# A change to a kernel

A Trainium2 kernel in raw Bass. Each change is traced through the code before it is run; then its result is given, and at the end why.

## The inputs

The reference program's inputs, by name, type and shape:

~~~text
L0_attn_x: float32 [2, 2048, 256]
L0_attn_Wq1: float32 [256, 256]
L0_attn_Wq2: float32 [256, 256]
L0_attn_Wk1: float32 [256, 256]
L0_attn_Wk2: float32 [256, 256]
L0_attn_Wv: float32 [256, 512]
L0_attn_Wo: float32 [512, 256]
L0_attn_lq1: float32 [16, 16]
L0_attn_lk1: float32 [16, 16]
L0_attn_lq2: float32 [16, 16]
L0_attn_lk2: float32 [16, 16]
L0_ffn_w1_w: float32 [1024, 256]
L0_ffn_w1_s: float32 [1024]
L0_ffn_w2_w: float32 [1024, 256]
L0_ffn_w2_s: float32 [1024]
L0_ffn_h1_w: float32 [1024, 1024]
L0_ffn_h1_s: float32 [1024]
L0_ffn_h2_w: float32 [1024, 1024]
L0_ffn_h2_s: float32 [1024]
L0_ffn_w3_w: float32 [256, 1024]
L0_ffn_w3_s: float32 [256]
~~~

## The kernel

This version passes the check below. Parts that the changes do not touch are left out, as marked.

~~~python
import math
from contextlib import ExitStack
import concourse.bass as bass
from concourse import mybir
F32 = mybir.dt.float32
F32R = mybir.dt.float32r
BF16 = mybir.dt.bfloat16
I32 = mybir.dt.int32
ACT = mybir.ActivationFunctionType
ALU = mybir.AluOpType
AXIS = mybir.AxisListType
BATCH, SEQ, EMBED = 2, 2048, 256
HEADS, HEAD_DIM = 16, 16
VALUE_DIM = 2 * HEAD_DIM
HIDDEN = 1024
TOKENS = BATCH * SEQ
PARTS = 128
TILE = 512
SUBS = TILE // PARTS
TILES = TOKENS // TILE
BLOCKS = TOKENS // PARTS
EC = EMBED // PARTS
HC = HIDDEN // PARTS
VC = HEADS * VALUE_DIM // PARTS
KEY_BLOCKS = SEQ // PARTS
QUERY_TILES = SEQ // TILE
SCALE = 1.0 / math.sqrt(HEAD_DIM)
LAM_INIT = 0.8 - 0.6 * math.exp(-0.3 * (12 - 1))
LN_EPS = 1e-5
LOWEST = -3.0e38
PARTS_KEPT = 2
SCORE_ROWS = 3 * HEAD_DIM
SHIFT_ROWS = 2
STACK_ROWS = SCORE_ROWS + SHIFT_ROWS
HALF_ROWS = 64
ONES_ROW = 32
# ... lines 37 to 44 left out
def ffn_views(whole):
    views = {name: whole[:, a:b, :] for name, (a, b) in FFN_CHUNKS.items()}
    views["w3t"] = views["w3t"].rearrange("p a (c e) -> p (a c) e", e=EMBED)
    return views
def layer_kernel(nc, x, xt, wqk, wv, wo, lq1, lk1, lq2, lk2, ffn, scales, s3, out):
    qk_raw = nc.dram_tensor("qk_raw", (2, EMBED, 2, TOKENS), F32, kind="Internal").ap()
    values = nc.dram_tensor("values", (HEADS, PARTS, BLOCKS, VALUE_DIM), F32, kind="Internal").ap()
    shift = nc.dram_tensor("shift", (SHIFT_ROWS, HEADS, 2, TOKENS), F32, kind="Internal").ap()
    ones = nc.dram_tensor("ones", (HALF_ROWS - SCORE_ROWS, TOKENS), F32, kind="Internal").ap()
    diffs = nc.dram_tensor("diffs", (BLOCKS, PARTS, HEADS, VALUE_DIM), F32, kind="Internal").ap()
    with ExitStack() as ctx:
        def sb(name, shape, dt=F32):
            return ctx.enter_context(nc.sbuf_tensor(name, shape, dt))
        keep = dict(
            scales=sb("scales", [PARTS, 4, HC]), counts=sb("counts", [PARTS, 2 * CHUNKS]), wide_col=sb("wide_col", [PARTS, 2]),
            s3=sb("s3", [PARTS, EMBED]),
            ident=sb("ident", [PARTS, PARTS]), neg_lam=sb("neg_lam", [PARTS, HEADS]),
            bound=sb("bound", [PARTS, 2]), exact=sb("exact", [PARTS, 1], I32), wide=sb("wide", [PARTS, 1], I32),
            low_rows=sb("low_rows", [PARTS, 2]), shift_row=sb("shift_row", [PARTS, 1]), safe_row=sb("safe_row", [PARTS, 1]),
# ... lines 64 to 68 left out
        sems, finish_credits = finish_sems(finish)
        max_sems, max_credits = maximum_sems(finish)
        attn_sems, attn_credits = attention_sems(finish)
# ... lines 72 to 88 stand in the diff
    def __enter__(self):
        return self
    def __exit__(self, *a):
        return self.ctx.__exit__(*a)
    def sb(self, name, shape, dt=F32):
        return self.ctx.enter_context(self.nc.sbuf_tensor(f"{self.phase}_{name}", shape, dt))
    def twins(self, name, shape):
        with self.nc.sbuf_tensor(f"{self.phase}_{name}_raw", shape, F32) as raw:
            pass
        return raw, self.sb(name, shape, F32R)
    def ps(self, name, shape):
        return self.ctx.enter_context(self.nc.psum_tensor(f"{self.phase}_{name}", shape, F32))
    def sem(self, name):
        return self.ctx.enter_context(self.nc.semaphore(f"{self.phase}_{name}"))
    def block(self):
        return self.ctx.enter_context(self.nc.Block())
def give_credits(eng, credits):
    for sem, n in credits:
        eng.sem_inc(sem, n)
def project_phase(nc, keep, rounded, heads, xt_in, wqk_in, wv_in, lam_in, ffn, ffn_s, qk_raw, values, shift, ones, later_credits):
    scales, s3 = ffn_s
    M_TILES = len(KINDS) * EC
    BANKS = 4
    COPIES = 6
    STAGES = 2
    PASSES = [(0, 0), (1, 0), (0, 1)]
    LAST = TILES - 1
    q0, k0, v0, spare = heads["q_raw"][0], heads["k_raw"][0], heads["v"][0], heads["spare"]
# ... lines 117 to 128 left out
        xt = [[room.sb(f"xt{u}_high", [PARTS, EC, TILE], F32R), low] for u, (_, low) in enumerate(xt_twins)]
# ... lines 130 to 135 left out
        ident = keep["ident"]
# ... lines 137 to 142 left out
        x_loaded = [room.sem(f"x_loaded{u}") for u in range(2)]
        w_loaded = [room.sem(f"w_loaded{n}") for n in range(STAGES)]
# ... lines 145 to 159 left out
        xt_high = room.sem("xt_high")
        xt_ready = room.sem("xt_ready")
        w_rounded = room.sem("w_rounded")
        compared = room.sem("compared")
# ... lines 164 to 171 left out
        cut_high = room.sem("cut_high")
        cut_done = room.sem("cut_done")
# ... lines 174 to 188 left out
            def load_x(t):
                sp.dma_start(xt_raw[t % 2][:, :, :].rearrange("p c n -> p (c n)"), xt_in[t]).then_inc(x_loaded[t % 2], 16)
# ... lines 191 to 414 left out
    for which, stack in enumerate((q, k)):
# ... lines 416 to 422 left out
    heads = dict(
        q_raw=[], q=[], k_raw=[], k=[], v=[],
        spare=room.sb("spare", [PARTS, 2, PIECE], F32R),
    )
# ... lines 427 to 431 left out
        raw, stack = room.twins(f"{name}{u}", [PARTS, TOKENS])
# ... lines 433 to 442 left out
MAX_STORES = 2 * 16
def maximum_sems(room):
    sems = {name: room.sem(f"max_{name}") for name in
            ("const_done", "loaded", "halved", "scored", "bank_free", "reduced", "row_ready", "transposed", "cut", "stored", "first_loaded")}
    credits = [(sems["bank_free"], MAX_BANKS), (sems["scored"], 1), (sems["cut"], MAX_CUTS), (sems["stored"], MAX_STORES), (sems["transposed"], 1)]
    return sems, credits
def maximum_phase(nc, keep, sems, heads, qk_raw, shift, ones):
    CHUNKS = MAX_CHUNKS
    NCH = len(CHUNKS)
    BANKS = MAX_BANKS
    CUTS = MAX_CUTS
    STORES = MAX_STORES
# ... lines 455 to 457 left out
    const_done, loaded, halved, scored, bank_free, reduced, row_ready, transposed, cut, stored, first_loaded = (
        sems[name] for name in ("const_done", "loaded", "halved", "scored", "bank_free", "reduced", "row_ready", "transposed", "cut", "stored", "first_loaded"))
    with Room(nc, "max") as room:
# ... lines 461 to 519 left out
                        nc.tensor.transpose(t_ps[:, :], row_max[:, :], keep["ident"][:, :]).then_inc(transposed, 1)
        @block.vector
        def _(dve):
            exact = dve.value_load(keep["exact"][0:1, 0:1])
            with dve.If(exact != 0):
                nc.vector.memset(chunk_max[:, :, :, :], LOWEST).then_inc(reduced, 1)
                dve.wait_ge(reduced, 1)
                with dve.Fori(0, HEADS) as h:
# ... lines 528 to 537 left out
                    for b in range(BATCH):
# ... lines 539 to 548 left out
                        nc.vector.tensor_scalar(neg[:, :], t_ps[:, :], -1.0, None, ALU.mult).then_inc(cut, 1)
                        dve.wait_ge(cut, CUTS * n + CUTS + 1)
                        nc.vector.tensor_copy(neg_parts[:, 0, :], neg[:, :]).then_inc(cut, 1)
# ... lines 552 to 566 stand in the diff
    for t in range(QUERY_TILES):
        order = [(j,) for j in range(SUBS * t + 1)]
# ... lines 569 to 571 left out
    END = [max(k for k, (t, _) in enumerate(STEPS) if t == tile) for tile in range(QUERY_TILES)]
# ... lines 573 to 575 left out
    NU = len(UNITS)
# ... lines 577 to 580 left out
    NS = len(STEPS)
    NT = QUERY_TILES
    SLOTS = 3
    D = VALUE_DIM
    VEC = 5
    LAST = HEADS - 1
# ... lines 587 to 596 left out
    with Room(nc, "attn") as room:
# ... lines 598 to 600 left out
        probs = [room.sb(f"probs{n}", [PARTS, BATCH, 2, TILE]) for n in range(PROBS)]
        sums_sb = room.sb("sums_sb", [PARTS, TILE])
        raw = room.sb("raw", [PARTS, SUBS * BATCH, 2, D])
# ... lines 604 to 609 stand in the diff
         shift_ready, shift_added, cut_high, cut_done, w_loaded, w_rounded, compared, wide_ready, wide_reduced, stacks_loaded, values_loaded) = (sems[name] for name in (
# ... lines 611 to 617 stand in the diff
        EARLY_CUTS = CUTS // BATCH
        HALVES = 2 * (CHUNKS - EARLY_CHUNKS)
        def half_chunk(n):
            k, half = divmod(n, 2)
            return EARLY_CHUNKS + k, bass.ts(half, PIECE)
        block = room.block()
        def all_heads(head):
            for h in range(HEADS):
                head(h, h % 2, h // 2, h == 0, h == LAST)
# ... lines 627 to 634 stand in the diff
                    sp.dma_start(v_sb[1 - u][:, :, :], values[h + 1]).then_inc(values_loaded[1 - u], 16)
                for n in (2 * h, 2 * h + 1):
                    if n < HALVES:
# ... lines 638 to 640 left out
                        sp.dma_start(stage, ffn[k, :, cols]).then_inc(w_loaded, 16)
                sp.wait_ge(diff_ready, NT * h + NT)
                for b in range(BATCH):
# ... lines 644 to 650 stand in the diff
                for k in range(NS):
                    if not CORNERS[k]:
                        continue
                    pool.wait_ge(exp_done, NU * h + LAST_UNIT[k] + 1)
                    pool.sem_inc(mask_begun, 1)
                    for place in CORNERS[k]:
# ... lines 657 to 665 stand in the diff
                for n, (k, batches) in enumerate(UNITS):
                    start = laid(k)[0][3]
                    width = TILE - start
# ... lines 669 to 675 left out
        def _(pe):
# ... lines 677 to 698 left out
            def weigh(h, u, k):
                t, blocks = STEPS[k]
                sums = sums_ps[t % 2]
                pe.wait_ge(exp_done, NU * h + LAST_UNIT[k] + 1)
                if CORNERS[k]:
# ... lines 704 to 709 stand in the diff
                            c = 2 * b + s
                            last = nc.tensor.matmul(sums[c * D:(c + 1) * D, off:TILE], v_sb[u][:, b * KEY_BLOCKS + j, :], probs[k % PROBS][:, b, s, place:place + width],
                                                    start=(j == 0), stop=(k == END[t] and j == blocks[-1]))
                last.then_inc(probs_free, 1)
            def turn(h, t):
                pe.wait_ge(sums_copied, NT * h + t + 1)
# ... lines 716 to 721 stand in the diff
                        return
                    h, u, k = h - 1, 1 - u, k + NS
                weigh(h, u, k)
                if k - TURN_LAG in END:
# ... lines 726 to 731 stand in the diff
                        if step == k:
# ... lines 733 to 740 left out
        def _(dve):
# ... lines 742 to 751 left out
            def cut_stacks(h, u, b):
                dmas = STACK_DMAS + (2 if b == 0 else 0)
                dve.wait_ge(stacks_loaded[u][b], 16 * dmas * ((h + 1) // 2))
                for i in range(b * EARLY_CUTS, (b + 1) * EARLY_CUTS):
                    name, piece = CUT_ORDER[i]
                    low_rows = keep["query_rows"][:, 0:1] if name == "q" else keep["low_rows"][:, 1:2]
                    cut_piece(nc, dve, heads[f"{name}_raw"][u][:, bass.ts(piece, PIECE)], heads[name][u][:, bass.ts(piece, PIECE)], spare[:, 0, :], low_rows, cut_high, TAIL + CUTS * (h - 1) + i, cut_done)
# ... lines 759 to 765 left out
            def sum_counts():
                dve.wait_ge(compared, HALVES)
                nc.vector.tensor_reduce(keep["wide_col"][:, 0:1], keep["counts"][:, 0:EARLY_CHUNKS + HALVES], AXIS.X, ALU.add).then_inc(wide_ready, 1)
# ... lines 769 to 782 stand in the diff
                dve.wait_ge(sums_bank_free, 2 + n + 1)
                nc.vector.reciprocal(recip[:, :, :], raw[:, :, :, D - 1]).then_inc(vec, 1)
                dve.wait_ge(vec, v0 + 1)
                nc.vector.tensor_tensor(sums[:, :, 0:D - 1], sums[:, :, 0:D - 1],
                                        recip[:, :, :].rearrange("p k s -> p (k s)").unsqueeze(2).to_broadcast([PARTS, 2 * SUBS * BATCH, D - 1]), ALU.mult).then_inc(vec, 1)
                dve.wait_ge(vec, v0 + 2)
                dve.wait_ge(stored, STORES * h + STORES)
                nc.vector.scalar_tensor_tensor(rows[:, :, 0:D - 1], raw[:, :, 1, 0:D - 1], keep["neg_lam"][:, bass.ts(h, 1)], raw[:, :, 0, 0:D - 1], ALU.mult, ALU.add).then_inc(vec, 1)
                dve.wait_ge(vec, v0 + 3)
                nc.vector.tensor_reduce(total[:, :], rows[:, :, 0:D - 1], AXIS.X, ALU.add).then_inc(vec, 1)
                dve.wait_ge(vec, v0 + 4)
# ... lines 794 to 799 stand in the diff
                          keep["low_rows"][:, i:i + 1], cut_high, i, cut_done)
# ... lines 801 to 823 stand in the diff
        block = room.block()
# ... lines 825 to 831 left out
def finish_sems(room):
    wo_loaded = room.sem("wo_loaded")
    heads_loaded = room.sem("heads_loaded")
    x_loaded = [room.sem(f"x_loaded{u}") for u in range(2)]
    squared = room.sem("squared")
    summed = room.sem("summed")
    head_vec = room.sem("head_vec")
    head_var_ready = room.sem("head_var_ready")
    head_root_ready = room.sem("head_root_ready")
    normed_ready = room.sem("normed_ready")
# ... lines 842 to 849 stand in the diff
    norm_sems = {which: dict(
        vec=room.sem(f"{which}_vec"), aggr_begun=room.sem(f"{which}_aggr_begun"), var_ready=room.sem(f"{which}_var_ready"),
        root_ready=room.sem(f"{which}_root_ready"), ready=room.sem(f"{which}_ready"),
    ) for which in ("mid", "y")}
    mid_turned = room.sem("mid_turned")
    xt_high = room.sem("xt_high")
    xt_ready = room.sem("xt_ready")
    up_projected = room.sem("up_projected")
    gate_ready = room.sem("gate_ready")
    gated = room.sem("gated")
# ... lines 860 to 866 left out
    y_free = room.sem("y_free")
# ... lines 868 to 876 stand in the diff
    D = VALUE_DIM
    HALF = SUBS // 2
    CUTS = 2 if split else 1
# ... lines 880 to 910 stand in the diff
        hid_ready = hid_low if split else gelu_done
        block = room.block()
        LAST = TILES - 1
        def all_tiles(eng, begin, tile, end):
            wide = eng.value_load(keep["wide"][0:1, 0:1])
# ... lines 916 to 924 stand in the diff
        def _(sp):
            def load_heads(n):
                sp.dma_start(heads_sb[:, :, :], d_v[n]).then_inc(heads_loaded, 16)
            def load_x(n, u):
                sp.dma_start(mid[u][:, :, :], x_v[n]).then_inc(x_loaded[u], 16)
            def store(t):
# ... lines 931 to 939 stand in the diff
                    sp.wait_ge(normed_turned, SUBS * t + SUBS)
                    load_heads(t + 1)
                if prior:
                    if more:
                        sp.wait_ge(y_added, SUBS * t)
                        load_x(t + 1, 1 - u)
                    store(t - 1)
# ... lines 947 to 952 stand in the diff
            def squares(n):
                pool.wait_ge(heads_loaded, 16 * n + 16)
# ... lines 955 to 958 left out
            def tile(t, u, r, prior, more):
                if more:
                    squares(t + 1)
            all_tiles(pool, lambda: None, tile, lambda: None)
        @block.tensor
        def _(pe):
            ident = keep["ident"]
            def turn_heads(n, s):
                pe.wait_ge(normed_ready, SUBS * n + s + 1)
                if s == 0:
                    pe.wait_ge(xt_ready, EC * n + EC)
                if s >= 2:
                    pe.wait_ge(normed_cut, SUBS * n + s - 1)
                for c in range(VC):
                    last = nc.tensor.transpose(turn_ps[s % 2][:, c * PARTS:(c + 1) * PARTS], heads_sb[:, s, c * PARTS:(c + 1) * PARTS], ident[:, :])
                last.then_inc(normed_turned, 1)
            def project(n, s):
                pe.wait_ge(normed_cut, SUBS * n + s + 1)
                if s == 0:
                    pe.wait_ge(y_free, SUBS * n + SUBS)
                for c in range(VC):
                    for k, (a, b) in enumerate(PASSES):
                        last = nc.tensor.matmul(y_ps[s // HALF][:, s % HALF, :], normed_t[a][:, c * PARTS:(c + 1) * PARTS], wo_p[b][:, c, :],
                                                start=(c == 0 and k == 0), stop=(c == VC - 1 and k == len(PASSES) - 1))
                last.then_inc(projected, 1)
            def turn_mid(n, u):
                pe.wait_ge(norm_sems["mid"]["ready"], SUBS * n + SUBS)
                for c in range(EC):
                    for s in range(SUBS):
# ... lines 988 to 997 stand in the diff
                    if s > 0:
                        project(0, s - 1)
# ... lines 1000 to 1048 left out
        def _(act):
# ... lines 1050 to 1053 left out
                act.wait_ge(norm_sems[which]["var_ready"], n + 1)
                nc.scalar.activation(norm_bufs[which]["root"][:, :], norm_bufs[which]["var"][:, :], ACT.Sqrt).then_inc(norm_sems[which]["root_ready"], 1)
# ... lines 1056 to 1060 left out
            def high_xt(n):
                for c in range(EC):
# ... lines 1063 to 1075 stand in the diff
                norm_root_of("mid", 0)
                high_xt(0)
# ... lines 1078 to 1117 left out
        def _(dve):
# ... lines 1119 to 1140 left out
            def low_heads(n, s):
                dve.wait_ge(normed_copied, SUBS * n + s + 1)
                nc.vector.tensor_tensor(normed_t[1][:, :], turn_ps[s % 2][:, :], normed_t[0][:, :].bitcast(F32), ALU.subtract).then_inc(normed_low, 1)
# ... lines 1144 to 1147 left out
                    nc.vector.bn_stats(bufs["stats"][:, s, :], rows[:, s, :]).then_inc(sems["vec"], 1)
                dve.wait_ge(sems["vec"], v0 + SUBS)
                dve.sem_inc(sems["aggr_begun"], 1)
                for s in range(SUBS):
                    nc.vector.bn_aggr(bufs["mean_var"][:, s, :], bufs["stats"][:, s, :]).then_inc(sems["vec"], 1)
                dve.wait_ge(sems["vec"], v0 + 2 * SUBS)
                nc.vector.tensor_scalar(bufs["var"][:, :], bufs["mean_var"][:, :, 1], LN_EPS, None, ALU.add).then_inc(sems["var_ready"], 1)
# ... lines 1155 to 1158 left out
                dve.wait_ge(sems["root_ready"], n + 1)
                nc.vector.reciprocal(quotient[:, :], root[:, :]).then_inc(sems["vec"], 1)
                dve.wait_ge(sems["vec"], v0 + 1)
                nc.vector.tensor_tensor(quotient[:, :], quotient[:, :], bufs["var"][:, :], ALU.mult).then_inc(sems["vec"], 1)
                dve.wait_ge(sems["vec"], v0 + 2)
                nc.vector.tensor_tensor(quotient[:, :], quotient[:, :], root[:, :], ALU.add).then_inc(sems["vec"], 1)
                dve.wait_ge(sems["vec"], v0 + 3)
                nc.vector.tensor_scalar(quotient[:, :], quotient[:, :], 0.5, None, ALU.mult).then_inc(sems["vec"], 1)
                dve.wait_ge(sems["vec"], v0 + 4)
                nc.vector.reciprocal(bufs["rstd"][:, :], quotient[:, :]).then_inc(sems["vec"], 1)
                dve.wait_ge(sems["vec"], v0 + 5)
                for s in range(SUBS):
                    nc.vector.tensor_scalar(rows[:, s, :], rows[:, s, :], bufs["mean_var"][:, s, 0:1], bufs["rstd"][:, s:s + 1],
                                            ALU.subtract, ALU.mult).then_inc(sems["ready"], 1)
# ... lines 1173 to 1181 left out
            def low_xt(n):
                for c in range(EC):
                    dve.wait_ge(xt_high, EC * n + c + 1)
                    nc.vector.tensor_tensor(xt[1][:, c, :], turn_ps[c][:, :], xt[0][:, c, :].bitcast(F32), ALU.subtract).then_inc(xt_ready, 1)
            def y_stats(t):
# ... lines 1187 to 1206 stand in the diff
                    if m < HC:
                        dve.wait_ge(gate_ready, n + 1)
# ... lines 1209 to 1286 left out
~~~

## The check

Each version is built for the chip and then run in the instruction-level simulator with its race detector on. The run must end, and the outputs must be finite and agree with the reference within bounds. A version can fail by a data race, a semaphore race, a deadlock, NaN or inf, wrong values, a read of memory that it has not written, or a refusal by the build. The simulator fills memory that was never written with NaN and refuses most reads of bytes that still belong to an earlier tile.

## Change 1, to the kernel above

~~~diff
--- before.py
+++ after.py
@@ -72,17 +72,18 @@
         with ExitStack() as weights:
             whole = weights.enter_context(nc.sbuf_tensor("ffn_r", [PARTS, CHUNKS, CHUNK], F32R))
             rounded = ffn_views(whole)
+            early = early_buffers(nc)
             with Room(nc, "heads") as room:
                 heads = first_head_buffers(room)
                 project_phase(nc, keep, whole, heads, xt, wqk, wv, (lq1, lk1, lq2, lk2), ffn, (scales, s3),
                               qk_raw, values, shift, ones, finish_credits + max_credits + attn_credits)
                 more_head_buffers(room, heads)
                 maximum_phase(nc, keep, max_sems, heads, qk_raw, shift, ones)
-                attention_phase(nc, keep, attn_sems, heads, qk_raw, shift, ones, values, ffn, whole, diffs)
-            finish_phase(nc, keep, sems, "split", True, rounded, x, wo, diffs, out)
+                attention_phase(nc, keep, attn_sems, heads, early, qk_raw, shift, ones, values, ffn, whole, x, wo, diffs)
+            finish_phase(nc, keep, sems, "split", True, rounded, early, attn_sems["stored"], x, wo, diffs, out)
         whole_w = sb("ffn_f", [PARTS, CHUNKS, CHUNK])
         load_weights_phase(nc, keep, ffn, whole_w)
-        finish_phase(nc, keep, sems, "full", False, ffn_views(whole_w), x, wo, diffs, out)
+        finish_phase(nc, keep, sems, "full", False, ffn_views(whole_w), None, attn_sems["stored"], x, wo, diffs, out)
 class Room:
     def __init__(self, nc, phase):
         self.nc, self.phase, self.ctx = nc, phase, ExitStack()
@@ -552,15 +553,38 @@
                         dve.wait_ge(cut, CUTS * n + CUTS + 2)
                         nc.vector.tensor_tensor(neg_parts[:, 1, :], neg[:, :], neg_parts[:, 0, :].bitcast(F32), ALU.subtract).then_inc(cut, 1)
 PROBS = 4
+EARLY_PASSES = [(0, 0), (1, 0), (0, 1)]
+EARLY_COLUMNS = 8448
+def early_buffers(nc):
+    with Room(nc, "early") as room:
+        def split(name, shape):
+            return [room.sb(f"{name}{k}", shape, F32R) for k in range(2)]
+        early = dict(normed_t=split("normed_t", [PARTS, VC * PARTS]), heads=room.sb("heads", [PARTS, SUBS, HEADS * VALUE_DIM]),
+                     mid=room.sb("mid", [PARTS, SUBS, EMBED]), xt=split("xt", [PARTS, EC, TILE]))
+        early["wo_raw"], low = room.twins("wo_low", [PARTS, VC, EMBED])
+        early["wo"] = [room.sb("wo_high", [PARTS, VC, EMBED], F32R), low]
+        for name in ("head_root", "head_quotient", "head_rstd"):
+            early[name] = room.sb(name, [PARTS, SUBS * HEADS])
+        early["norm"] = norm_buffers(room, "mid")
+    return early
+def norm_buffers(room, which):
+    return dict(
+        stats=room.sb(f"{which}_stats", [PARTS, SUBS, 6]), mean_var=room.sb(f"{which}_mean_var", [PARTS, SUBS, 2]),
+        var=room.sb(f"{which}_var", [PARTS, SUBS]), root=room.sb(f"{which}_root", [PARTS, SUBS]),
+        quotient=room.sb(f"{which}_quotient", [PARTS, SUBS]), rstd=room.sb(f"{which}_rstd", [PARTS, SUBS]),
+    )
 def attention_sems(room):
     sems = {name: room.sem(f"attn_{name}") for name in
             ("scored", "exp_done", "mask_begun", "masked", "probs_free", "sums_copied", "turned", "sums_bank_free", "vec", "diff_ready", "stored",
-             "shift_ready", "shift_added", "cut_high", "cut_done", "w_loaded", "w_rounded", "compared", "wide_ready", "wide_reduced")}
+             "shift_ready", "shift_added", "cut_high", "cut_done", "w_loaded", "w_rounded", "compared", "wide_ready", "wide_reduced",
+             "head_squared", "head_summed", "x_in", "wo_in", "heads_in", "heads_whole", "early_wo_high", "early_wo_low", "early_var_ready", "early_root_ready",
+             "early_vec", "early_normed", "early_turned", "early_high", "early_low", "early_projected", "early_added", "early_mid_vec", "early_mid_var_ready",
+             "early_mid_root_ready", "early_mid_ready")}
     sems["values_loaded"] = [room.sem(f"attn_values_loaded{u}") for u in range(2)]
     sems["stacks_loaded"] = [[room.sem(f"attn_stacks_loaded{u}{b}") for b in range(BATCH)] for u in range(2)]
     credits = [(sems["probs_free"], PROBS), (sems["sums_bank_free"], 2), (sems["turned"], 1), (sems["stored"], 16 * BATCH)]
     return sems, credits
-def attention_phase(nc, keep, sems, heads, qk_raw, shift, ones, values, ffn, rounded, diffs):
+def attention_phase(nc, keep, sems, heads, early, qk_raw, shift, ones, values, ffn, rounded, x, wo, diffs):
     SINGLE_AT = (1, 1, 1, 11)
     PAIR_AT = (2, 6, 7, 10)
     STEPS = []
@@ -604,6 +628,8 @@
         recip = room.sb("recip", [PARTS, SUBS * BATCH, 2])
         total = room.sb("total", [PARTS, SUBS * BATCH])
         diff = room.sb("diff", [PARTS, KEY_BLOCKS * BATCH, D])
+        head_square = room.sb("head_square", [PARTS, SUBS, D])
+        head_var = room.sb("head_var", [PARTS, SUBS * HEADS])
         s_ps = [room.ps(f"s_ps{n}", [PARTS, 2, TILE]) for n in range(SLOTS)]
         sums_ps = [room.ps(f"sums_ps{n}", [PARTS, TILE]) for n in range(2)]
         (scored, exp_done, mask_begun, masked, probs_free, sums_copied, turned, sums_bank_free, vec, diff_ready, stored,
@@ -611,7 +637,18 @@
              "scored", "exp_done", "mask_begun", "masked", "probs_free", "sums_copied", "turned", "sums_bank_free", "vec", "diff_ready", "stored",
              "shift_ready", "shift_added", "cut_high", "cut_done", "w_loaded", "w_rounded", "compared", "wide_ready", "wide_reduced",
              "stacks_loaded", "values_loaded"))
+        (head_squared, head_summed, x_in, wo_in, heads_in, heads_whole, early_wo_high, early_wo_low, early_var_ready, early_root_ready, early_vec, early_normed,
+         early_turned, early_high, early_low, early_projected, early_added, early_mid_vec, early_mid_var_ready, early_mid_root_ready, early_mid_ready) = (sems[name] for name in (
+             "head_squared", "head_summed", "x_in", "wo_in", "heads_in", "heads_whole", "early_wo_high", "early_wo_low", "early_var_ready", "early_root_ready", "early_vec", "early_normed",
+             "early_turned", "early_high", "early_low", "early_projected", "early_added", "early_mid_vec", "early_mid_var_ready", "early_mid_root_ready", "early_mid_ready"))
         STORES = 16 * BATCH
+        KNOWN = LAST * D
+        VAR_AT = END[1]
+        WIDE_AT = END[1] + 2
+        MID_AT = END[2] + 11
+        EARLY = {END[1] + 4: [("turn", 0)], END[1] + 7: [("project", 0)], END[1] + 8: [("turn", 1)], END[1] + 10: [("project", 1)],
+                 END[2] + 3: [("turn", 2)], END[2] + 5: [("project", 2)], END[2] + 6: [("turn", 3)], END[2] + 8: [("project", 3)],
+                 END[2] + 12: [("mid", 0)], END[3]: [("mid", 1)]}
         TAIL = 2
         CUT_ORDER = [(name, piece) for piece in range(PIECES) for name in ("k", "q")]
         CUTS = len(CUT_ORDER)
@@ -627,8 +664,13 @@
         @block.sync
         def _(sp):
             def head(h, u, r, first, last):
-                if not last:
-                    sp.wait_ge(probs_free, PROBS + NS * h)
+                sp.wait_ge(probs_free, PROBS + NS * h)
+                if last:
+                    sp.dma_start(early["mid"][:, :, :], x.rearrange("b (t s p) e -> (b t) p s e", s=SUBS, p=PARTS)[0]).then_inc(x_in, 16)
+                    sp.dma_start(early["wo_raw"][:, :, :], wo.rearrange("(c p) n -> p c n", p=PARTS)).then_inc(wo_in, 16)
+                    sp.wait_ge(stored, STORES + STORES * LAST)
+                    sp.dma_start(early["heads"][:, :, 0:KNOWN], diffs[0:SUBS].rearrange("s p h d -> p s (h d)")[:, :, 0:KNOWN]).then_inc(heads_in, 16)
+                else:
                     load_shift(sp.dma_start, q_raw[1 - u], shift, stacks_loaded[1 - u][0], h + 1, slice(0, TOKENS))
                     for b in range(BATCH):
                         load_stacks(sp.dma_start, q_raw[1 - u], k_raw[1 - u], qk_raw, ones, stacks_loaded[1 - u][b], h + 1, STACK_ROWS, slice(b * SEQ, (b + 1) * SEQ))
@@ -644,7 +686,6 @@
                     sp.dma_start(diffs[b * KEY_BLOCKS:(b + 1) * KEY_BLOCKS, :, h, :].rearrange("k p n -> p k n"),
                                  diff[:, :, :].rearrange("p (k b) n -> p k b n", b=BATCH)[:, :, b, :]).then_inc(stored, 16)
             all_heads(head)
-            sp.wait_ge(stored, STORES + STORES * HEADS)
         @block.gpsimd
         def _(pool):
             for h in range(HEADS):
@@ -657,9 +698,15 @@
                         corner = probs[k % PROBS][:, :, :, place:place + PARTS].rearrange("p b s n -> p (b s) n")
                         pool.affine_select(out=corner, in_=corner, compare_op=ALU.is_ge, fill=0.0, base=0,
                                            pattern=[[0, 2 * BATCH], [1, PARTS]], channel_multiplier=-1).then_inc(masked, 1)
-                    if h == LAST and k == END[1]:
+                    if h == LAST and k == VAR_AT:
+                        pool.wait_ge(early_var_ready, 1)
+                        pool.tensor_scalar(early["head_root"][:, :], head_var[:, :], 0.5, None, ALU.pow).then_inc(early_root_ready, 1)
+                    if h == LAST and k == WIDE_AT:
                         pool.wait_ge(wide_ready, 1)
                         pool.partition_all_reduce(keep["wide_col"][:, 1:2], keep["wide_col"][:, 0:1], PARTS, bass.bass_isa.ReduceOp.max).then_inc(wide_reduced, 1)
+                    if h == LAST and k == MID_AT:
+                        pool.wait_ge(early_mid_var_ready, 1)
+                        pool.tensor_scalar(early["norm"]["root"][:, :], early["norm"]["var"][:, :], 0.5, None, ALU.pow).then_inc(early_mid_root_ready, 1)
         @block.scalar
         def _(act):
             for h in range(HEADS):
@@ -704,6 +751,8 @@
                     pe.wait_ge(masked, MASKS[-1] * h + MASKS[k])
                 if blocks[0] == 0:
                     pe.wait_ge(sums_bank_free, NT * h + t + 1)
+                    if h == LAST and t == NT - 1:
+                        pe.wait_ge(early_added, SUBS // 2)
                 for j, off, width, place in laid(k):
                     for b in range(BATCH):
                         for s in range(2):
@@ -716,6 +765,33 @@
                 for i in range(SUBS):
                     last = nc.tensor.transpose(sums_ps[t % 2][:, i * PARTS:(i + 1) * PARTS], sums_sb[:, i * PARTS:(i + 1) * PARTS], keep["ident"][:, :])
                 last.then_inc(turned, 1)
+            def turn_heads(s):
+                pe.wait_ge(early_normed, s + 1)
+                if s in (0, SUBS // 2):
+                    pe.wait_ge(sums_bank_free, NT * LAST + (2 + 2 if s == 0 else 2 + 3))
+                else:
+                    pe.wait_ge(early_added, s)
+                for c in range(VC):
+                    last = nc.tensor.transpose(sums_ps[1 - s // 2][:, c * PARTS:(c + 1) * PARTS], early["heads"][:, s, c * PARTS:(c + 1) * PARTS], keep["ident"][:, :])
+                last.then_inc(early_turned, 1)
+            def project(s):
+                if s == 0:
+                    pe.wait_ge(early_wo_low, 1)
+                pe.wait_ge(early_low, s + 1)
+                for c in range(VC):
+                    for i, (a, b) in enumerate(EARLY_PASSES):
+                        last = nc.tensor.matmul(sums_ps[1 - s // 2][:, 0:EMBED], early["normed_t"][a][:, c * PARTS:(c + 1) * PARTS], early["wo"][b][:, c, :],
+                                                start=(c == 0 and i == 0), stop=(c == VC - 1 and i == len(EARLY_PASSES) - 1))
+                last.then_inc(early_projected, 1)
+            def turn_mid(c):
+                pe.wait_ge(early_mid_ready, SUBS)
+                if c == 0:
+                    pe.wait_ge(early_added, SUBS)
+                else:
+                    pe.wait_ge(early_low, SUBS + c)
+                for s in range(SUBS):
+                    last = nc.tensor.transpose(sums_ps[0][:, s * PARTS:(s + 1) * PARTS], early["mid"][:, s, c * PARTS:(c + 1) * PARTS], keep["ident"][:, :])
+                last.then_inc(early_turned, 1)
             def use(h, u, first, k):
                 if k < 0:
                     if first:
@@ -726,6 +802,9 @@
                     turn(h, END.index(k - TURN_LAG))
                 elif k - TURN_LAG + NS in END and not first:
                     turn(h - 1, END.index(k - TURN_LAG + NS))
+                if h == LAST:
+                    for what, n in EARLY.get(k, []):
+                        {"turn": turn_heads, "project": project, "mid": turn_mid}[what](n)
             def head(h, u, r, first, last):
                 for k in range(NS):
                     for n, (step, _) in enumerate(UNITS):
@@ -769,14 +848,17 @@
             def set_wide():
                 dve.wait_ge(wide_reduced, 1)
                 nc.vector.tensor_scalar(keep["wide"][:, :], keep["wide_col"][:, 1:2], 0.0, None, ALU.is_gt)
-            def tile(h, t):
+            def copy_sums(h, t):
                 n = NT * h + t
-                bank = sums_ps[t % 2]
                 dve.wait_ge(probs_free, PROBS + NS * h + END[t] + 1)
                 dve.wait_ge(turned, n + 1)
-                nc.vector.tensor_copy(sums_sb[:, :], bank[:, :]).then_inc(sums_copied, 1)
+                nc.vector.tensor_copy(sums_sb[:, :], sums_ps[t % 2][:, :]).then_inc(sums_copied, 1)
+            def take_turned(h, t):
+                n = NT * h + t
                 dve.wait_ge(turned, n + 2)
-                nc.vector.tensor_copy(raw[:, :, :, :].rearrange("p k s d -> p (k s d)"), bank[:, :]).then_inc(sums_bank_free, 1)
+                nc.vector.tensor_copy(raw[:, :, :, :].rearrange("p k s d -> p (k s d)"), sums_ps[t % 2][:, :]).then_inc(sums_bank_free, 1)
+            def finish_tile(h, t):
+                n = NT * h + t
                 v0 = VEC * n
                 rows = diff[:, SUBS * BATCH * t:SUBS * BATCH * (t + 1), :]
                 sums = raw[:, :, :, :].rearrange("p k s d -> p (k s) d")
@@ -794,6 +876,119 @@
                 nc.vector.tensor_scalar(rows[:, :, D - 1], total[:, :], -1.0, None, ALU.mult).then_inc(vec, 1)
                 dve.wait_ge(vec, v0 + 5)
                 dve.sem_inc(diff_ready, 1)
+            def tile(h, t):
+                copy_sums(h, t)
+                take_turned(h, t)
+                finish_tile(h, t)
+            def early_rows():
+                return diff[:, 0:SUBS * BATCH:BATCH, :]
+            def square_heads(h):
+                if h > 0:
+                    dve.wait_ge(head_summed, h)
+                nc.vector.tensor_tensor(head_square[:, :, :], early_rows(), early_rows(), ALU.mult).then_inc(head_squared, 1)
+                dve.wait_ge(head_squared, h + 1)
+                nc.vector.tensor_reduce(head_var[:, :].rearrange("p (s h) -> p s h", h=HEADS)[:, :, h], head_square[:, :, :], AXIS.X, ALU.add).then_inc(head_summed, 1)
+            def early_var():
+                nc.vector.tensor_copy(early["heads"][:, :, KNOWN:KNOWN + D], early_rows()).then_inc(heads_whole, 1)
+                dve.wait_ge(head_summed, HEADS)
+                nc.vector.tensor_scalar(head_var[:, :], head_var[:, :], 1.0 / D, LN_EPS, ALU.mult, ALU.add).then_inc(early_var_ready, 1)
+            def early_wo():
+                dve.wait_ge(wo_in, 16)
+                nc.vector.tensor_copy(early["wo"][0][:, :, :], early["wo_raw"][:, :, :]).then_inc(early_wo_high, 1)
+                dve.wait_ge(early_wo_high, 1)
+                nc.vector.tensor_tensor(early["wo"][1][:, :, :], early["wo_raw"][:, :, :], early["wo"][0][:, :, :].bitcast(F32), ALU.subtract).then_inc(early_wo_low, 1)
+            def early_rstd():
+                root, quotient = early["head_root"], early["head_quotient"]
+                dve.wait_ge(early_root_ready, 1)
+                nc.vector.reciprocal(quotient[:, :], root[:, :]).then_inc(early_vec, 1)
+                dve.wait_ge(early_vec, 1)
+                nc.vector.tensor_tensor(quotient[:, :], quotient[:, :], head_var[:, :], ALU.mult).then_inc(early_vec, 1)
+                dve.wait_ge(early_vec, 2)
+                nc.vector.tensor_tensor(quotient[:, :], quotient[:, :], root[:, :], ALU.add).then_inc(early_vec, 1)
+                dve.wait_ge(early_vec, 3)
+                nc.vector.reciprocal(early["head_rstd"][:, :], quotient[:, :]).then_inc(early_vec, 1)
+                dve.wait_ge(early_vec, 4)
+                dve.wait_ge(heads_in, 16)
+                dve.wait_ge(heads_whole, 1)
+            def early_norm(s):
+                rows = early["heads"][:, s, :].rearrange("p (h d) -> p h d", d=D)
+                rstd = early["head_rstd"][:, s * HEADS:(s + 1) * HEADS].unsqueeze(2).to_broadcast([PARTS, HEADS, D])
+                nc.vector.scalar_tensor_tensor(rows, rows, 2.0 * (1.0 - LAM_INIT), rstd, ALU.mult, ALU.mult).then_inc(early_normed, 1)
+            def early_split(n, high, low):
+                bank = sums_ps[1 - n // 2 if n < SUBS else 0]
+                dve.wait_ge(early_turned, n + 1)
+                nc.vector.tensor_copy(high, bank[:, :]).then_inc(early_high, 1)
+                dve.wait_ge(early_high, n + 1)
+                nc.vector.tensor_tensor(low, bank[:, :], high.bitcast(F32), ALU.subtract).then_inc(early_low, 1)
+            def early_heads(s):
+                early_split(s, early["normed_t"][0][:, :], early["normed_t"][1][:, :])
+            def early_add(s):
+                dve.wait_ge(early_projected, s + 1)
+                if s == 0:
+                    dve.wait_ge(x_in, 16)
+                nc.vector.tensor_tensor(early["mid"][:, s, :], sums_ps[1 - s // 2][:, 0:EMBED], early["mid"][:, s, :], ALU.add).then_inc(early_added, 1)
+            def early_mid_stats():
+                bufs = early["norm"]
+                dve.wait_ge(early_added, SUBS)
+                for s in range(SUBS):
+                    nc.vector.bn_stats(bufs["stats"][:, s, :], early["mid"][:, s, :]).then_inc(early_mid_vec, 1)
+                dve.wait_ge(early_mid_vec, SUBS)
+                for s in range(SUBS):
+                    nc.vector.bn_aggr(bufs["mean_var"][:, s, :], bufs["stats"][:, s, :]).then_inc(early_mid_vec, 1)
+                dve.wait_ge(early_mid_vec, 2 * SUBS)
+                nc.vector.tensor_scalar(bufs["var"][:, :], bufs["mean_var"][:, :, 1], LN_EPS, None, ALU.add).then_inc(early_mid_var_ready, 1)
+            def early_mid_norm():
+                bufs = early["norm"]
+                quotient, root = bufs["quotient"], bufs["root"]
+                v0 = 2 * SUBS
+                dve.wait_ge(early_mid_root_ready, 1)
+                nc.vector.reciprocal(quotient[:, :], root[:, :]).then_inc(early_mid_vec, 1)
+                dve.wait_ge(early_mid_vec, v0 + 1)
+                nc.vector.tensor_tensor(quotient[:, :], quotient[:, :], bufs["var"][:, :], ALU.mult).then_inc(early_mid_vec, 1)
+                dve.wait_ge(early_mid_vec, v0 + 2)
+                nc.vector.tensor_tensor(quotient[:, :], quotient[:, :], root[:, :], ALU.add).then_inc(early_mid_vec, 1)
+                dve.wait_ge(early_mid_vec, v0 + 3)
+                nc.vector.tensor_scalar(quotient[:, :], quotient[:, :], 0.5, None, ALU.mult).then_inc(early_mid_vec, 1)
+                dve.wait_ge(early_mid_vec, v0 + 4)
+                nc.vector.reciprocal(bufs["rstd"][:, :], quotient[:, :]).then_inc(early_mid_vec, 1)
+                dve.wait_ge(early_mid_vec, v0 + 5)
+                for s in range(SUBS):
+                    nc.vector.tensor_scalar(early["mid"][:, s, :], early["mid"][:, s, :], bufs["mean_var"][:, s, 0:1], bufs["rstd"][:, s:s + 1],
+                                            ALU.subtract, ALU.mult).then_inc(early_mid_ready, 1)
+            def early_xt(c):
+                early_split(SUBS + c, early["xt"][0][:, c, :], early["xt"][1][:, c, :])
+            def last_head(h):
+                sum_counts()
+                tile(h, 0)
+                square_heads(h)
+                early_var()
+                early_wo()
+                copy_sums(h, 1)
+                early_rstd()
+                early_norm(0)
+                early_norm(1)
+                take_turned(h, 1)
+                finish_tile(h, 1)
+                early_norm(2)
+                early_norm(3)
+                for s in range(2):
+                    early_heads(s)
+                    early_add(s)
+                copy_sums(h, 2)
+                take_turned(h, 2)
+                early_heads(2)
+                finish_tile(h, 2)
+                early_add(2)
+                set_wide()
+                early_heads(3)
+                early_add(3)
+                early_mid_stats()
+                early_mid_norm()
+                early_xt(0)
+                copy_sums(h, 3)
+                early_xt(1)
+                take_turned(h, 3)
+                finish_tile(h, 3)
             add_shift(0)
             for i, name in enumerate(("q", "k")):
                 cut_piece(nc, dve, heads[f"{name}_raw"][0][:, bass.ts(TILES - 1, TILE)], heads[name][0][:, bass.ts(TILES - 1, TILE)], spare[:, 0, :],
@@ -801,23 +996,19 @@
             for t in range(1, QUERY_TILES):
                 add_shift(t)
             finish_query_rows()
-            for h in range(HEADS):
-                if h == LAST:
-                    sum_counts()
+            for h in range(LAST):
                 tile(h, 0)
+                square_heads(h)
                 tile(h, 1)
-                if h < LAST:
-                    cut_stacks(h + 1, 1 - h % 2, 0)
+                cut_stacks(h + 1, 1 - h % 2, 0)
                 tile(h, 2)
-                if h < LAST:
-                    cut_stacks(h + 1, 1 - h % 2, 1)
-                else:
-                    set_wide()
+                cut_stacks(h + 1, 1 - h % 2, 1)
                 if 2 * h < HALVES:
                     round_half(2 * h)
                 tile(h, 3)
                 if 2 * h + 1 < HALVES:
                     round_half(2 * h + 1)
+            last_head(LAST)
 def load_weights_phase(nc, keep, ffn, whole):
     with Room(nc, "wide") as room:
         loaded = room.sem("loaded")
@@ -842,8 +1033,6 @@
     normed_turned = room.sem("normed_turned")
     normed_copied = room.sem("normed_copied")
     normed_low = room.sem("normed_low")
-    wo_high = room.sem("wo_high")
-    wo_low = room.sem("wo_low")
     projected = room.sem("projected")
     mid_added = room.sem("mid_added")
     y_added = room.sem("y_added")
@@ -868,9 +1057,9 @@
     stored = room.sem("stored")
     credits = [(summed, 2), (xt_ready, EC), (gelu_done, LAYERS), (hid_low, LAYERS), (y_free, 2 * SUBS), (stored, 16)]
     return (wo_loaded, heads_loaded, x_loaded, squared, summed, head_vec, head_var_ready, head_root_ready, normed_ready, normed_turned,
-            normed_copied, normed_low, wo_high, wo_low, projected, mid_added, y_added, norm_sems, mid_turned, xt_high, xt_ready, up_projected, gate_ready, gated,
+            normed_copied, normed_low, projected, mid_added, y_added, norm_sems, mid_turned, xt_high, xt_ready, up_projected, gate_ready, gated,
             gated_high, gated_low, hid_projected, gelu_done, hid_high, hid_low, y_projected, y_free, stored), credits
-def finish_phase(nc, keep, sems, phase, split, weights, x, wo, diffs, out):
+def finish_phase(nc, keep, sems, phase, split, weights, early, diffs_stored, x, wo, diffs, out):
     x_v = x.rearrange("b (t s p) e -> (b t) p s e", s=SUBS, p=PARTS)
     out_v = out.rearrange("b (t s p) e -> (b t) p s e", s=SUBS, p=PARTS)
     d_v = diffs.rearrange("(t s) p h d -> t p s (h d)", s=SUBS)
@@ -880,31 +1069,27 @@
     part_type = F32R if split else F32
     PASSES = [(0, 0), (1, 0), (0, 1)] if split else [(0, 0)]
     with Room(nc, phase) as room:
-        wo_p = [room.sb(f"wo{k}", [PARTS, VC, EMBED], part_type) for k in range(CUTS)]
-        heads_sb = room.sb("heads", [PARTS, SUBS, HEADS * D])
+        if early:
+            room.sb("early", [PARTS, EARLY_COLUMNS])
+        wo_p = early["wo"] if early else [room.sb("wo", [PARTS, VC, EMBED])]
+        heads_sb = early["heads"] if early else room.sb("heads", [PARTS, SUBS, HEADS * D])
         square = [room.sb(f"square{n}", [PARTS, HEADS, D]) for n in range(2)]
         head_var = room.sb("head_var", [PARTS, SUBS * HEADS])
-        head_root = room.sb("head_root", [PARTS, SUBS * HEADS])
-        head_quotient = room.sb("head_quotient", [PARTS, SUBS * HEADS])
-        head_rstd = room.sb("head_rstd", [PARTS, SUBS * HEADS])
-        normed_t = [room.sb(f"normed_t{k}", [PARTS, VC * PARTS], part_type) for k in range(CUTS)]
-        mid = [room.sb(f"mid{u}", [PARTS, SUBS, EMBED]) for u in range(2)]
-        xt = [room.sb(f"xt{k}", [PARTS, EC, TILE], part_type) for k in range(CUTS)]
+        head_root, head_quotient, head_rstd = (early[name] if early else room.sb(name, [PARTS, SUBS * HEADS]) for name in ("head_root", "head_quotient", "head_rstd"))
+        normed_t = early["normed_t"] if early else [room.sb("normed_t", [PARTS, VC * PARTS])]
+        mid = [early["mid"] if early else room.sb("mid0", [PARTS, SUBS, EMBED]), room.sb("mid1", [PARTS, SUBS, EMBED])]
+        xt = early["xt"] if early else [room.sb("xt", [PARTS, EC, TILE])]
         gate = [room.sb(f"gate{n}", [PARTS, TILE]) for n in range(2)]
         whole = [room.sb(f"whole{n}", [PARTS, TILE]) for n in range(2 * CUTS - 2)]
         hid_a = [room.sb(f"hid_a{k}", [PARTS, HC, TILE], part_type) for k in range(CUTS)]
         hid_b = [room.sb(f"hid_b{k}", [PARTS, HC, TILE], part_type) for k in range(CUTS)]
         y = room.sb("y", [PARTS, SUBS, EMBED])
-        norm_bufs = {which: dict(
-            stats=room.sb(f"{which}_stats", [PARTS, SUBS, 6]), mean_var=room.sb(f"{which}_mean_var", [PARTS, SUBS, 2]),
-            var=room.sb(f"{which}_var", [PARTS, SUBS]), root=room.sb(f"{which}_root", [PARTS, SUBS]),
-            quotient=room.sb(f"{which}_quotient", [PARTS, SUBS]), rstd=room.sb(f"{which}_rstd", [PARTS, SUBS]),
-        ) for which in ("mid", "y")}
+        norm_bufs = {"mid": early["norm"] if early else norm_buffers(room, "mid"), "y": norm_buffers(room, "y")}
         hid_ps = [room.ps(f"hid_ps{n}", [PARTS, TILE]) for n in range(4)]
         y_ps = [room.ps(f"y_ps{n}", [PARTS, HALF, EMBED]) for n in range(2)]
         turn_ps = [room.ps(f"turn_ps{n}", [PARTS, TILE]) for n in range(2)]
         (wo_loaded, heads_loaded, x_loaded, squared, summed, head_vec, head_var_ready, head_root_ready, normed_ready, normed_turned,
-         normed_copied, normed_low, wo_high, wo_low, projected, mid_added, y_added, norm_sems, mid_turned, xt_high, xt_ready, up_projected, gate_ready, gated,
+         normed_copied, normed_low, projected, mid_added, y_added, norm_sems, mid_turned, xt_high, xt_ready, up_projected, gate_ready, gated,
          gated_high, gated_low, hid_projected, gelu_done, hid_high, hid_low, y_projected, y_free, stored) = sems
         normed_cut = normed_low if split else normed_copied
         gated_ready = gated_low if split else gated
@@ -916,9 +1101,13 @@
             with eng.If(wide == 0 if split else wide != 0):
                 begin()
                 tile(0, 0, 0, False, True)
-                with eng.Fori(0, (TILES - 2) // 2) as i:
-                    tile(2 * i + 1, 1, i, True, True)
-                    tile(2 * i + 2, 0, i + 1, True, True)
+                if split:
+                    for t in range(1, LAST):
+                        tile(t, t % 2, t // 2, True, True)
+                else:
+                    with eng.Fori(0, (TILES - 2) // 2) as i:
+                        tile(2 * i + 1, 1, i, True, True)
+                        tile(2 * i + 2, 0, i + 1, True, True)
                 tile(LAST, LAST % 2, LAST // 2, True, False)
                 end()
         @block.sync
@@ -931,9 +1120,12 @@
                 sp.wait_ge(norm_sems["y"]["ready"], SUBS * t + SUBS)
                 sp.dma_start(out_v[t], y[:, :, :]).then_inc(stored, 16)
             def begin():
-                load_heads(0)
-                load_x(0, 0)
-                sp.dma_start(y[:, :, :] if split else wo_p[0][:, :, :], wo.rearrange("(c p) n -> p c n", p=PARTS)).then_inc(wo_loaded, 16)
+                if early:
+                    give_credits(sp, [(heads_loaded, 16), (x_loaded[0], 16)])
+                else:
+                    load_heads(0)
+                    load_x(0, 0)
+                    sp.dma_start(wo_p[0][:, :, :], wo.rearrange("(c p) n -> p c n", p=PARTS)).then_inc(wo_loaded, 16)
                 load_x(1, 1)
             def tile(t, u, r, prior, more):
                 if more:
@@ -947,6 +1139,7 @@
             def end():
                 store(LAST)
                 sp.wait_ge(stored, 16 + 16 * TILES)
+            sp.wait_ge(diffs_stored, 16 * BATCH + 16 * BATCH * HEADS)
             all_tiles(sp, begin, tile, end)
         @block.gpsimd
         def _(pool):
@@ -988,10 +1181,10 @@
                         last = nc.tensor.transpose(turn_ps[c][:, s * PARTS:(s + 1) * PARTS], mid[u][:, s, c * PARTS:(c + 1) * PARTS], ident[:, :])
                     last.then_inc(mid_turned, 1)
             def begin():
-                if split:
-                    pe.wait_ge(wo_low, 1)
-                else:
-                    pe.wait_ge(wo_loaded, 16)
+                if early:
+                    give_credits(pe, [(normed_turned, SUBS), (projected, SUBS), (mid_turned, EC)])
+                    return
+                pe.wait_ge(wo_loaded, 16)
                 for s in range(SUBS + 1):
                     if s < SUBS:
                         turn_heads(0, s)
@@ -1063,13 +1256,13 @@
                     act.wait_ge(mid_turned, EC * n + c + 1)
                     nc.scalar.copy(xt[0][:, c, :], turn_ps[c][:, :]).then_inc(xt_high if split else xt_ready, 1)
             def begin():
+                if early:
+                    give_credits(act, [(squared, SUBS), (head_root_ready, 1), (normed_copied, SUBS), (norm_sems["mid"]["root_ready"], 1), (xt_high, EC)])
+                    return
                 act.wait_ge(heads_loaded, 16)
                 for s in range(SUBS):
                     act.wait_ge(summed, s + 1)
                     nc.scalar.activation(square[s % 2][:, :, :].rearrange("p h d -> p (h d)"), heads_sb[:, s, :], ACT.Square).then_inc(squared, 1)
-                if split:
-                    act.wait_ge(wo_loaded, 16)
-                    nc.scalar.copy(wo_p[0][:, :, :], y[:, :, :]).then_inc(wo_high, 1)
                 head_root_of(0)
                 for s in range(SUBS):
                     copy_heads(0, s)
@@ -1187,20 +1380,17 @@
                 dve.wait_ge(y_added, SUBS * t + SUBS)
                 norm_stats("y", t, y)
             def begin():
+                if early:
+                    mid_sems = norm_sems["mid"]
+                    give_credits(dve, [(xt_ready, EC), (summed, SUBS), (head_vec, 4), (head_var_ready, 1), (normed_ready, SUBS), (normed_low, SUBS), (mid_added, 2),
+                                       (mid_sems["vec"], 2 * SUBS + 5), (mid_sems["aggr_begun"], 1), (mid_sems["var_ready"], 1), (mid_sems["ready"], SUBS)])
+                    return
                 sum_squares(0)
-                if split:
-                    dve.wait_ge(wo_high, 1)
-                    nc.vector.tensor_tensor(wo_p[1][:, :, :], y[:, :, :], wo_p[0][:, :, :].bitcast(F32), ALU.subtract).then_inc(wo_low, 1)
                 norm_heads(0)
-                if split:
-                    for s in range(SUBS):
-                        low_heads(0, s)
                 for half in range(2):
                     add_attention(0, 0, 0, half)
                 mid_stats(0, 0)
                 norm_apply("mid", 0, mid[0])
-                if split:
-                    low_xt(0)
             def tile(t, u, r, prior, more):
                 for m in range(HC + 1):
                     n = HC * t + m
~~~

### Trace

1. Hunks in order.
- Kernel body: `early_buffers(nc)` runs after `ffn_r`, and its Room closes before Room "heads" opens. Both finish calls get `early` or None, plus the attention `stored` semaphore.
- New helpers `early_buffers` and `norm_buffers`, and 21 new attention semaphores.
- Attention: `head_square`, `head_var`, and the constants VAR_AT, WIDE_AT, MID_AT, EARLY.
- SP: in the last head, loads of x, wo and diffs; the final wait on `stored` goes.
- Pool: two pow instructions, and a moved all-reduce.
- PE: turn, project and mid steps in `sums_ps`.
- DVE: `tile` split in three, and `last_head`.
- Finish: the buffers come from `early`; `wo_high` and `wo_low` go; the split loop is unrolled; `begin` gives credits on SP, PE, ACT and DVE; SP waits on `diffs_stored`.

2. Size of the early area. In bytes: normed_t 4096, heads 8192, mid 4096, xt 8192, wo low and high 8192, three head arrays 768, norm 192. The sum is 33728. If each 16-byte norm array is padded to 32, it is 33792, which is `EARLY_COLUMNS` 8448 * 4. The `split_early` tensor therefore reserves the same bytes in the finish room.

3. What lies under those bytes in attention? `spare` and the u=0 twins come first (16 KiB per stack); part of the allocation order is left out. In head 15, u is 1. SP waits `probs_free >= PROBS + NS*15`, so every matmul of head 14 is complete before x and wo land. The heads load also waits `stored >= STORES + STORES*15`, so heads 0 to 14 are in DRAM. KNOWN = 480 columns come from DRAM, and `early_var` writes the last 32. `early_rows` takes rows 0, 2, 4, 6, which are batch 0, blocks 0 to 3. The rows agree.

4. Does Pool ever reach its new instructions? Steps without corners are skipped by `continue`. Step counts of 3, 7, 11 and 15 follow from the single and pair groups, so END = 2, 9, 20, 35. VAR_AT = 9 is the pair of tile 1. WIDE_AT = 11 is the single at position 1 of tile 2. MID_AT = 31 is position 10 of tile 3, the pair. All have corners, on the assumption that the left-out insertion lines do what the names say.

5. PSUM banks. Heads 0 and 1 use bank 1 at steps 13 to 19. `turn_heads(0)` waits `sums_bank_free >= 64`: credit 2 plus 62, so tile 1 has been copied out. Tile 3 starts in bank 1 at step 21 and waits `early_added >= 2`. Heads 2 and 3 use bank 0 after value 65, which is tile 2. `project(s)` waits `early_low >= s+1`, after both DVE reads. `turn_mid(1)` waits `early_low >= 5`. No two engines meet in a bank.

6. Deadlock between DVE and PE? DVE does `copy_sums(1)`, norms 0 and 1, then `take_turned(1)`. PE has turned tile 1 before step 13 if TURN_LAG is at most 4; tile 2 before step 23 needs at most 3. The value is left out. At step 32 PE waits for the mid norm. DVE needs Pool at step 31, whose exp and masks PE has already consumed. `copy_sums(3)` needs step 35's weigh, which precedes `mid 1`. The chain runs to its end.

7. DVE chains. `square_heads` waits `head_summed >= h` before reusing `head_square`, then `head_squared >= h+1`. `early_rstd` leaves out the 0.5, and `early_norm` multiplies by 2.0. The Trainium skill says DVE's drain does not make a same-engine read-after-write safe. Each dependent pair here has a wait: early_vec 1 to 4, early_high n+1, early_mid_vec up to 13.

8. Is the removed `stored` wait replaced? SP waits for 32 + 512 at the start of finish, before loading heads of tile 1. Other engines may write finish buffers over `diff` without that wait. By size these are the end of `hid_b` and `y`, used late in tile 0. Whether work on tile 1's heads comes before them is in left-out lines, so this stays open and no fault is claimed.

9. Finish credits against old increments. heads_loaded is 16, x_loaded[0] 16, normed_turned 4, projected 4, mid_turned 2, summed 4, head_vec 4, mid vec 13, xt_ready 2. These match what the skipped `begin` produced. SP's, PE's and DVE's credits are each given by the engine that later raises the semaphore.

10. Is that also true of `squared`? ACT gives `(squared, SUBS)`, as its old `begin` squared tile 0. Later tiles are squared by Pool in `squares(t + 1)`; its inner lines are left out, and the increment there is inferred. In the old code Pool's first one was ordered after ACT. `heads_loaded >= 32` needed SP's load, that needed `normed_turned >= 4` from real transposes, those needed `normed_ready` from DVE, and DVE needed ACT's squares.

11. Follow the new chain. SP meets `normed_turned >= 4` from PE's credit alone, and Pool meets `heads_loaded >= 32` from SP. Pool's first wait on `summed` would be met from credits alone. No printed link leads from ACT's `sem_inc(squared, 4)` to Pool's increment. DVE's wait for tile 1's first square would be at 5. If Pool is first, the value goes 1, 2, then 6, and ACT's credit meets the wait. If ACT is first, Pool's first increment meets it. Either of the two engines, with no order between them, can bring the last increment that the wait needs.

12. Does the arithmetic excuse it? Pool can add at most 4 before the next load, so 5 does need ACT's 4; the data would be right. The race detector may still object to the unordered increments on one semaphore. This corrects step 9: the counts match, but the giving engine does not.

13. Weighing. The data path, banks, masks and values close, and nothing points to NaN or wrong numbers. The forecast is a semaphore race on `squared` in the split finish phase. It is tempered by the harmless arithmetic and the left-out body of `squares`. Behind it stands the possible overlap with `diff`. If the version passes, the riskiest new access is the x load into `early["mid"]` over head 14's stack, closed by `sp.wait_ge(probs_free, PROBS + NS * h)`.

Verdict before the run: it fails with a semaphore race (chance of passing: 50 in 100).

### Result

The version was refused by the build.

~~~text
AssertionError: tensor_scalar on nc.gpsimd: op0=pow and op1=bypass must each be one of bypass, add, subtract, mult, max, min, is_equal, is_gt, is_ge, is_le, is_lt, the Pool engine's TENSOR_SCALAR op set (neuron-cc: NCC_IXCG966 "Instruction engine check failed (Pool)"; a bit-vector op pair is a Vector-engine-only form there, NCC_IBIR766). not_equal and the bit-vector ops run on nc.vector.tensor_scalar; divide, pow, mod and abs_max on neither engine's tensor_scalar
  line 1474, in kernel: layer_kernel(nc, *args, out)
  line 82, in layer_kernel: attention_phase(nc, keep, attn_sems, heads, early, qk_raw, shift, ones, values, ffn, whole, x, wo, diffs)
  line 689, in attention_phase: @block.gpsimd
  line 703, in _: pool.tensor_scalar(early["head_root"][:, :], head_var[:, :], 0.5, None, ALU.pow).then_inc(early_root_ready, 1)
~~~

## Trying a fix

The message refuses `op0=pow` on `nc.gpsimd`: Pool's `tensor_scalar` has no such op, and the Vector engine's has none either. Change 1 brings it in at line 703, `pool.tensor_scalar(early["head_root"]..., ALU.pow)`. The same slip stands under `k == MID_AT`, where `early["norm"]["root"]` is written; the build stopped before it. A repair has to supply both square roots in another form, once each, and still raise `early_root_ready` and `early_mid_root_ready`. ScalarE already runs `ACT.Sqrt` in the finish phase. In its exp loop, the first unit after `LAST_UNIT[VAR_AT]` or `LAST_UNIT[MID_AT]` marks the place that Pool waited for. Apart from this, steps 10 to 12 likely hold: ACT gives `squared` its credit while Pool's left-out increments follow unordered. Giving that credit on Pool orders them.

~~~diff
--- before.py
+++ after.py
@@ -699,17 +699,17 @@
                         pool.affine_select(out=corner, in_=corner, compare_op=ALU.is_ge, fill=0.0, base=0,
                                            pattern=[[0, 2 * BATCH], [1, PARTS]], channel_multiplier=-1).then_inc(masked, 1)
-                    if h == LAST and k == VAR_AT:
-                        pool.wait_ge(early_var_ready, 1)
-                        pool.tensor_scalar(early["head_root"][:, :], head_var[:, :], 0.5, None, ALU.pow).then_inc(early_root_ready, 1)
                     if h == LAST and k == WIDE_AT:
                         pool.wait_ge(wide_ready, 1)
                         pool.partition_all_reduce(keep["wide_col"][:, 1:2], keep["wide_col"][:, 0:1], PARTS, bass.bass_isa.ReduceOp.max).then_inc(wide_reduced, 1)
-                    if h == LAST and k == MID_AT:
-                        pool.wait_ge(early_mid_var_ready, 1)
-                        pool.tensor_scalar(early["norm"]["root"][:, :], early["norm"]["var"][:, :], 0.5, None, ALU.pow).then_inc(early_mid_root_ready, 1)
         @block.scalar
         def _(act):
             for h in range(HEADS):
                 for n, (k, batches) in enumerate(UNITS):
+                    if h == LAST and n == LAST_UNIT[VAR_AT] + 1:
+                        act.wait_ge(early_var_ready, 1)
+                        nc.scalar.activation(early["head_root"][:, :], head_var[:, :], ACT.Sqrt).then_inc(early_root_ready, 1)
+                    if h == LAST and n == LAST_UNIT[MID_AT] + 1:
+                        act.wait_ge(early_mid_var_ready, 1)
+                        nc.scalar.activation(early["norm"]["root"][:, :], early["norm"]["var"][:, :], ACT.Sqrt).then_inc(early_mid_root_ready, 1)
                     start = laid(k)[0][3]
                     width = TILE - start
@@ -1153,5 +1153,8 @@
                 if more:
                     squares(t + 1)
-            all_tiles(pool, lambda: None, tile, lambda: None)
+            def begin():
+                if early:
+                    give_credits(pool, [(squared, SUBS)])
+            all_tiles(pool, begin, tile, lambda: None)
         @block.tensor
         def _(pe):
@@ -1258,5 +1261,5 @@
             def begin():
                 if early:
-                    give_credits(act, [(squared, SUBS), (head_root_ready, 1), (normed_copied, SUBS), (norm_sems["mid"]["root_ready"], 1), (xt_high, EC)])
+                    give_credits(act, [(head_root_ready, 1), (normed_copied, SUBS), (norm_sems["mid"]["root_ready"], 1), (xt_high, EC)])
                     return
                 act.wait_ge(heads_loaded, 16)
~~~

Both pow instructions are gone, and `ACT.Sqrt` is accepted elsewhere in the kernel. ACT now stalls before the exp of steps 10 and 32 until DVE has the variances. Those need PE work of tile 0 and `project` 3 at step 28, which should be reachable with exp done through 9 and 31, though PE's lag is left out. The credit on Pool precedes its own increments. Still hidden may be the finish space, the `diff` overlap of step 8, or another semaphore race. Chance of passing: 57 in 100.

The patched version passed the check.

The run confirms that the build accepts both roots as `ACT.Sqrt` and that the check passes; the patched version was not run on a chip. The patch cures the fault. It gives up Pool's roots beside ACT's exp stream: ACT now waits for both variances. The race on `squared` is not proven. The try guessed at the left-out `squares` and PE's lag.

## Why change 1 failed

The deciding rule comes from the message: an engine's `tensor_scalar` takes only the ops of its own set, and for Pool the builder checks them as it traces the block. The simulator and its race detector run only on a version that the build accepts. The kernel before the change was safe because it took its roots on ScalarE, where the Trainium skill's ScalarE page lists `Sqrt` among the activation functions.

On a chip. The build refuses this version, so no program exists and nothing reaches a chip.

The trace in hindsight. No step asked whether the two new Pool instructions are legal. Step 4 asked only whether Pool reaches them and closed on step numbers; step 6 relied on Pool for the mid norm without naming the op. The printed line `0.5, None, ALU.pow` on `pool.tensor_scalar` shows engine, instruction and op, enough for a reader who knows Pool's op set. The printed kernel takes this root elsewhere with `nc.scalar.activation(..., ACT.Sqrt)`, and no printed line of it uses `pow`, a sign of a new form to be tested.

Step 13 therefore claimed too much in saying that the data path closes. The race on `squared` in steps 10 to 12 rested on increments inside the left-out body of `squares`. The verdict named that race, but the version was refused before the race detector could run. The patched version moves that credit to Pool and, in the same patch, the roots to ScalarE, so its pass does not confirm that race. The open overlap with `diff` in step 8 is unchanged in the patched version, which passed. The byte sum 33728, padded to 33792, is correct on recount.

To carry over. When a change puts a new arithmetic instruction on Pool or on another engine, check the pair of instruction and ALU op against that engine's set before tracing any semaphore: `pow` was refused in `tensor_scalar`, while ScalarE's `ACT.Sqrt` was accepted for the same root.
